# A change to a kernel

A Trainium2 kernel in raw Bass. Each change is traced through the code before it is run; then its result is given, and at the end why.

## The inputs

From the reference program:

~~~python
kernel_name = 'mk_flamingo_gated_d2_seqx_r2_f53e9f'
~~~

The reference program's inputs, by name, type and shape:

~~~text
x: float32 [8, 512, 512]
ctx_1024: float32 [8, 120, 512]
mask_BxS2_ik0: int32 [8, 120]
g_xattn: float32 [2]
g_ffn: float32 [2]
L0_xattn_W_q: float32 [512, 512]
L0_xattn_W_k: float32 [512, 512]
L0_xattn_W_v: float32 [512, 512]
L0_xattn_W_o: float32 [512, 512]
L0_ffn_Wc: float32 [512, 32, 4]
L0_ffn_bc: float32 [32, 4]
L0_ffn_W1: float32 [32, 4, 512, 32]
L0_ffn_b1: float32 [32, 4, 32]
L0_ffn_W2: float32 [32, 4, 512, 32]
L0_ffn_b2: float32 [32, 4, 512]
L1_xattn_Wq: float32 [512, 512]
L1_xattn_bq: float32 [512]
L1_xattn_Wk: float32 [512, 512]
L1_xattn_bk: float32 [512]
L1_xattn_Wv: float32 [512, 512]
L1_xattn_bv: float32 [512]
L1_xattn_Wo: float32 [512, 512]
L1_xattn_bo: float32 [512]
L1_ffn_W_r: float32 [512, 512]
L1_ffn_W_k: float32 [512, 512]
L1_ffn_W_v: float32 [512, 512]
L1_ffn_mu_r: float32 [512]
L1_ffn_mu_k: float32 [512]
~~~

## The kernel

This version passes the check below. Parts that the changes do not touch are left out, as marked.

~~~python
from contextlib import ExitStack
import concourse.bass as bass
import numpy as np
from concourse import mybir
ALU = mybir.AluOpType
ACT = mybir.ActivationFunctionType
AX = mybir.AxisListType
F32 = mybir.dt.float32
F32R = mybir.dt.float32r
I32 = mybir.dt.int32
P = 128
B, T, D = 8, 512, 512
S2 = 120
H, DK = 16, 32
C = D // P
NT = T // P
HJ = P // DK
ES, EF, G = 128, 32, 32
NG = B * T // G
GB = T // G
GT = P // G
NTILE = B * NT
EJ = P // EF
EK = ES // EJ
# ... lines 25 to 29 left out
def f(ap):
    return ap.bitcast(F32)
LN_STEPS = 4
class Steps:
    def __init__(self, eng, sem, base=0):
        self.eng, self.sem, self.base, self.n = eng, sem, base, 0
    def count(self, ins):
        ins.then_inc(self.sem, 1)
        self.n += 1
    def link(self, ins):
        self.count(ins)
        self.eng.wait_ge(self.sem, self.base + self.n)
def tools(nc, ctx):
    def sb(name, shape, dt=F32):
        return ctx.enter_context(nc.sbuf_tensor(name, shape, dt))
    def banks(*names):
        return {n: ctx.enter_context(nc.psum_tensor(n, [P, 512], F32)) for n in names}
    sems = []
    def sem(name):
        sems.append(nc.alloc_semaphore(name=name))
        return sems[-1]
    def clear():
        nc.clear_and_free_semaphores(sems)
        nc.all_engine_barrier()
    ctx.callback(clear)
    return sb, banks, sem
# ... lines 56 to 62 left out
        last = pe.matmul(out, al, bh, start=False, stop=(c == C - 1))
    return last
def keys_and_values(nc, ctx_t, weights, biases, mask, mask_t, x, kh_d, kl_d, v_d, xn_d):
    N = B * S2
    HALF = N // 2
    with ExitStack() as ctx:
        sb, banks, sem = tools(nc, ctx)
        raw = sb("kv_raw", [P, 4, C, D])
# ... lines 71 to 84 left out
        ps = banks("kv_p0", "kv_p1", "kv_p2", "kv_p3")
        NB = 4
        full = [sem(f"kv_full{i}") for i in range(NB)]
# ... lines 88 to 94 left out
        x_in, x_st = [sem(f"kv_x_in{i}") for i in range(2)], [sem(f"kv_x_st{i}") for i in range(2)]
        const, ve_done, rstd_done, xn_done = (sem("kv_" + s) for s in ("const", "ve_done", "rstd_done", "xn_done"))
        chain, pchain = sem("kv_chain"), sem("kv_pchain")
        bank = [ps[f"kv_p{i}"] for i in range(NB)]
# ... lines 99 to 309 left out
            def _(pe):
                for n, (lay, kind, u) in enumerate(units):
                    i = 2 * lay + (kind == "v")
                    if n:
                        pe.wait_ge(lo_done, C * (i + 2))
                    if n >= NB:
                        was, of, k = units[n - NB]
                        read_out = v_done if of == "v" else k_raw if was else k_lo
                        pe.wait_ge(read_out, k + 1 + (8 if of == "v" and was else 0))
                    if kind == "k":
                        m, half = u // 2, u % 2
                        cols = slice(half * HALF, (half + 1) * HALF)
                        last = three_passes(
                            pe, bank[n % NB][:, 0:HALF],
                            lambda c: (wh[:, i, c, m * P:(m + 1) * P], wl[:, i, c, m * P:(m + 1) * P]),
                            lambda c: (ch[:, c, cols], cl[:, c, cols]),
                            None if n else lambda c: pe.wait_ge(lo_done, C + c + 1))
                    else:
                        cols = slice(u * S2, (u + 1) * S2)
                        last = three_passes(pe, bank[n % NB][0:S2, :],
                                            lambda c: (ch[:, c, cols], cl[:, c, cols]),
                                            lambda c: (wh[:, i, c, :], wl[:, i, c, :]))
                    last.then_inc(full[n % NB], 1)
class Uses:
    def __init__(self, before, turn, last, after=(), first=None):
        self.before, self.turn, self.last, self.after = before, turn, last, after
        self.first = turn if first is None else first
# ... lines 337 to 349 left out
def attention(nc, lay, io):
    route, merge = lay == 0, lay == 1
    if route:
        S = Uses(["max"] * C + ["score"], ["score"] * 3 + ["bc"] + ["max"] * C + ["score"], ["score"] * 3 + ["bc"])
# ... lines 354 to 358 left out
    else:
        S = Uses(["ln1"] + ["max"] * C + ["score"], ["score"] * 3 + ["ln1", "bc"] + ["max"] * C + ["score"],
# ... lines 361 to 365 left out
    XS = 3 if merge else 2
    TQ = T // 4
    WV = (("w", W), ("v", V))
    TW = (("t", TB), ("w", W))
    with ExitStack() as ctx:
        sb, banks, sem = tools(nc, ctx)
# ... lines 372 to 377 left out
        xn = sb(n_("xn"), [P, NT, D])
# ... lines 379 to 389 left out
        part = sb(n_("part"), [P, 1])
# ... lines 391 to 402 left out
            chosen = sb(n_("chosen"), [P, NT, ES])
# ... lines 404 to 409 left out
            rp = sb(n_("rp"), [ES, NT, GT, D])
# ... lines 411 to 413 left out
        ps = banks(*(n_("b" + b) for b in names))
        bank = {k: ps[n_("b" + k)] for k in names}
        full, free = {k: sem(n_("full_" + k)) for k in names}, {k: sem(n_("free_" + k)) for k in names}
        x_in, x_st = sem(n_("x_in")), sem(n_("x_st"))
# ... lines 418 to 436 left out
        def turns(eng, turn, last=1):
# ... lines 438 to 444 left out
        with nc.Block() as block:
# ... lines 446 to 625 left out
                def turn(i):
                    last = last_turn(i)
                    if route and not first_turn(i):
                        power(i - 1)
                    if merge and not last:
                        power(i + 1)
                        add_bias(i + 1)
                    for g in range(C):
                        pool.wait_ge(a_hi, C * i + g + 1)
                        pool.tensor_tensor(atl[:, g], pvs[:, g], f(ath[:, g]), ALU.subtract).then_inc(a_lo, 1)
                    if merge and not last:
                        pool.wait_ge(full["m"], M.n(i, "sum", 0) + 1)
                        weigh_sums(i + 1)
# ... lines 639 to 642 left out
            def _(act):
# ... lines 644 to 648 left out
                def first_norm(i, cs):
                    for c in cs:
                        k, use = turned(i, c)
                        act.wait_ge(full[k], use + 1)
                        act.activation(xth[:, c], bank[k][:, :], ACT.Copy).then_inc(xt_hi, 1)
                def second_norm(i, cs):
                    for c in cs:
                        k, uses = TW[c % 2]
                        act.wait_ge(full[k], uses.n(i, "ln2", c // 2) + 1)
                        act.activation(ath[:, c], bank[k][:, :], ACT.Copy).then_inc(yt_hi, 1)
                def queries(i, ms):
                    for m in ms:
                        k, uses = WV[m % 2]
# ... lines 662 to 673 left out
                def high_parts(i):
                    hi, raw = ((wqh, raw_q), (woh, raw_o))[i]
# ... lines 676 to 747 left out
            def _(dve):
                steps = Steps(dve, dchain)
                def low_parts(i):
                    hi, lo, raw = ((wqh, wql, raw_q), (woh, wol, raw_o))[i]
# ... lines 752 to 757 left out
                def variance(steps, count, ins):
                    steps.link(ins)
                    steps.count(dve.memset(mark[:, NT:NT + 1], 0.0))
                    for t in range(NT):
                        ins = dve.bn_aggr(mv[:, t, :], stats[:, t, :])
# ... lines 763 to 773 left out
                def merged(steps, i, j, t):
                    k, uses = TW[t % 2]
# ... lines 776 to 794 left out
                def queries(j, ms):
                    for m in ms:
                        k = WV[m % 2][0]
                        dve.wait_ge(q_hi, C * j + m + 1)
                        src, dst = bank[k][:, :], ql[:, m]
                        if merge:
                            ins = dve.scalar_tensor_tensor(out=dst, in0=src, scalar=bq[:, m:m + 1], in1=f(qh[:, m]),
                                                           op0=ALU.add, op1=ALU.subtract)
                        else:
                            ins = dve.tensor_tensor(dst, src, f(qh[:, m]), ALU.subtract)
# ... lines 805 to 815 left out
                if merge:
# ... lines 817 to 819 left out
                    for t in range(NT):
                        ins = merged(steps, None, 0, t)
# ... lines 822 to 858 left out
                def turn(i):
# ... lines 860 to 871 left out
                    elif not last:
                        for t in range(NT):
                            ins = merged(steps, i, j, t)
# ... lines 875 to 897 left out
                    for t in range(NT):
                        k, uses = WV[t % 2]
# ... lines 900 to 907 left out
                        if route:
                            dve.wait_ge(free[k], uses.n(i, "o", t // 2) + 1)
                            ins = statistics(steps, xs[:, i % XS], t)
# ... lines 911 to 922 left out
            def _(pe):
                def first_norm(i, cs):
# ... lines 925 to 928 left out
                    for c in cs:
                        if merge:
                            k, use = f"s{c}", S.n(i, "ln1", 0)
                        else:
                            k, uses = TW[c % 2]
                            use = uses.n(i, "ln1", c // 2)
                        pe.wait_ge(free[k], use)
# ... lines 936 to 939 left out
                def second_norm(i, cs):
                    pe.wait_ge(normed, NT * i)
                    for c in cs:
                        k, uses = TW[c % 2]
                        pe.wait_ge(free[k], uses.n(i, "ln2", c // 2))
# ... lines 945 to 948 left out
                def first_ready(i):
                    def ready(c):
                        k, use = (f"s{c}", S.n(i, "ln1", 0)) if merge else \
                            (TW[c % 2][0], TW[c % 2][1].n(i, "ln1", c // 2))
                        pe.wait_ge(free[k], use + 1)
# ... lines 954 to 956 left out
                def queries(i, m):
                    k, uses = WV[m % 2]
                    pe.wait_ge(free[k], uses.n(i, "q", m // 2))
                    cols = slice(m * P, (m + 1) * P)
# ... lines 961 to 978 left out
                def scores(i, j, g):
                    use = S.n(i, "score", g - 1)
                    if g == 0:
                        pe.wait_ge(k_in, 16 * (j + 1))
                        for k, uses in WV:
                            pe.wait_ge(free[k], uses.n(i, "q", 1) + 1)
                    for b in range(HJ):
                        pe.wait_ge(free[f"s{b}"], use)
                    for n, rhs in enumerate((qh[:, g], ql[:, g], qh[:, g], mt[:, :])):
                        if g == 0 and n == 3:
                            pe.wait_ge(free["t"], TB.n(i, "mt", 0) + 1)
                        for b in range(HJ):
                            at = slice(b * DK, (b + 1) * DK)
                            lhs = kbd[at, g, b * S2:(b + 1) * S2] if n < 2 else (kl if n == 2 else mpick)[at, g, :]
                            ins = pe.matmul(bank[f"s{b}"][0:S2, :], lhs, rhs[at], start=(n == 0), stop=(n == 3))
                            if n == 3:
                                ins.then_inc(full[f"s{b}"], 1)
                def merge_tile(i, j, t):
                    k, uses = TW[t % 2]
                    if t == 0:
                        pe.wait_ge(permb_in, 16 * (j + 1))
                    pe.wait_ge(free[k], uses.n(i, "merge", t // 2))
                    out, cols = bank[k], slice(t * P, (t + 1) * P)
                    pe.matmul(out[:, :], permb[:, cols], b2h[:, :], start=True, stop=False, skip_group_check=True)
                    pe.matmul(out[:, :], permb[:, cols], b2l[:, :], start=False, stop=False, skip_group_check=True)
                    pe.wait_ge(rp_in[t], 16 * (j + 1))
                    for a in range(GT):
                        col = t * P + a * G
                        last = pe.matmul(out[a * G:(a + 1) * G, :], f(permb[:, col:col + G]), rp[:, t, a, :],
                                         start=False, stop=True, skip_group_check=True)
# ... lines 1009 to 1033 left out
                def choices(i):
                    pe.wait_ge(permed, i)
                    pe.wait_ge(free["t"], TB.n(i, "chosen", 0))
                    for t in range(NT):
                        last = pe.transpose(bank["t"][:, t * ES:(t + 1) * ES], perm[:, t * P:(t + 1) * P], ident[:, :])
                    last.then_inc(full["t"], 1)
                def turn(i):
                    last_, tail = last_turn(i), route and not first_turn(i)
                    merging = merge and not last_
                    def values(g):
                        for b in range(HJ):
                            pe.wait_ge(free[f"s{b}"], (S.n(i, "score", g - 1) if g else S.n(prior(i), "score", -1)) + 1)
                        if g == 0:
                            pe.wait_ge(free["m"], M.n(i, "sum", 0))
# ... lines 1048 to 1050 left out
                        for q in range(C):
                            for a in range(HJ):
                                ins = pe.matmul(bank["m"][a * DK:(a + 1) * DK, 0:TQ], sums[:, g, q, :],
                                                pr[:, (HJ * g + a) % RING, q * TQ:(q + 1) * TQ],
                                                start=(g == 0 and q == 0), stop=(g == C - 1 and q == C - 1),
                                                skip_group_check=True)
                        if g == C - 1:
                            ins.then_inc(full["m"], 1)
                        pe.wait_ge(free["v"], V.n(i, "pv", g))
                        for a in range(HJ):
                            h = HJ * g + a
                            ins = pe.matmul(bank["v"][a * DK:(a + 1) * DK, :], v[:, h * DK:(h + 1) * DK],
                                            pr[:, h % RING, :], start=True, stop=True)
                        ins.then_inc(full["v"], 1)
                    def spread(g):
                        k = f"s{g}"
                        pe.wait_ge(free[k], S.n(i, "bc", 0))
                        if g == 0:
                            pe.wait_ge(free["m"], M.n(i, "sum", 0) + 1)
                        for q in range(C):
                            ins = pe.matmul(bank[k][:, q * TQ:(q + 1) * TQ], bc[:, g, q, :], rx[:, :], start=True,
                                            stop=True)
                        ins.then_inc(full[k], 1)
# ... lines 1074 to 1076 left out
                    elif route and not last_:
# ... lines 1078 to 1083 left out
                    elif route and not last_:
# ... lines 1085 to 1101 left out
                    for g in range(C):
                        spread(g)
# ... lines 1104 to 1115 left out
                    for t in range(NT):
                        k, uses = WV[t % 2]
                        pe.wait_ge(free[k], uses.n(i, "o", t // 2))
                        out, cols = bank[k][:, :], slice(t * P, (t + 1) * P)
                        for m in range(C):
                            if t == 0:
                                pe.wait_ge(a_lo, C * i + m + 1)
                            pe.matmul(out, ath[:, m, cols], woh[:, m, :], start=(m == 0), stop=False)
                            pe.matmul(out, ath[:, m, cols], wol[:, m, :], start=False, stop=False)
                            ins = pe.matmul(out, atl[:, m, cols], woh[:, m, :], start=False, stop=(m == C - 1))
                            if m == C - 1:
                                ins.then_inc(full[k], 1)
                            if not last_:
                                if t < 2:
                                    max_tile(i, i + 1, 2 + t, m)
                                if t == NT - 1 and m == 0:
                                    max_rows(i)
                                if t == NT - 1 and m == 1:
                                    scores(i, i + 1, 0)
                turns(pe, turn)
                if route:
                    second_norm(B, range(C))
                    logits(B)
# ... lines 1139 to 1395 stand in the diff
        if c < 2:
            return 0 if i is None else i + 1
        return 0 if i is None else 3 * i + 1
    def out_use(i, t):
        return 3 * i + 1 + t // 2 + (0 if last_turn(i) else 1)
    last_turn = lambda i: isinstance(i, int) and i == B - 1
    with ExitStack() as ctx:
        sb, banks, sem = tools(nc, ctx)
        wh, wl = sb("f_wh", [P, 3, C, D], F32R), sb("f_wl", [P, 3, C, D], F32R)
        ident, mhalf = sb("f_ident", [P, P]), sb("f_mhalf", [P, NT])
        mu, gate = sb("f_mu", [P, 2, C]), sb("f_gate", [P, 1])
        x4 = sb("f_x4", [P, 4, NT, D])
        xn = sb("f_xn", [P, NT, D])
        stats, mv = sb("f_stats", [P, NT, 6]), sb("f_mv", [P, NT, 2])
        mark = sb("f_mark", [P, 1])
        ve, rstd = sb("f_ve", [P, NT]), sb("f_rstd", [P, NT])
        xt, dif = sb("f_xt", [P, C, T + 1]), sb("f_dif", [P, C, T])
        mix = sb("f_mix", [P, 2, 2, T])
        xm = [[sb(f"f_xm{a}{b}", [P, C, T], F32R) for b in "hl"] for a in "kr"]
        ka, kk = sb("f_ka", [P, 2, T]), sb("f_kk", [P, 2, T])
        kh, kl = sb("f_kh", [P, C, T], F32R), sb("f_kl", [P, C, T], F32R)
        th, tmp = sb("f_th", [P, NT, D]), sb("f_tmp", [P, 2, D])
        names = [f"f_{a}{b}" for a in "tkrv" for b in range(2)]
        bank = banks(*names)
        full, free = {k: sem(k + "_full") for k in names}, {k: sem(k + "_free") for k in names}
        w_in, c_in, x_in, x_st = [sem(f"f_w_in{i}") for i in range(3)], sem("f_c_in"), sem("f_x_in"), sem("f_x_st")
# ... lines 1422 to 1428 left out
        with nc.Block() as block:
            @block.sync
            def _(sp):
                def load_x(j):
                    sp.dma_start(x4[:, j % 4], io["x"][j].rearrange("(t p) d -> p t d", p=P)).then_inc(x_in, 16)
                load_x(0)
                for i in range(2):
                    sp.dma_start(mu[:, i, :], io["mu"][i]).then_inc(c_in, 16)
                sp.dma_start(gate[:, :], io["gate"].partition_broadcast(P)).then_inc(c_in, 16)
                for i in range(3):
                    sp.dma_start(raws[i], io["w"][i].rearrange("(c p) n -> p c n", p=P)).then_inc(w_in[i], 16)
                sp.wait_ge(x_in, 16)
                load_x(1)
                def turn(i):
                    if not isinstance(i, int):
                        sp.wait_ge(x_st, 16 * i)
                        sp.sem_inc(stored, 1)
                        sp.wait_ge(xn_done, NT * (i + 2))
                        load_x(i + 2)
                    sp.wait_ge(out_done, NT * (i + 1))
                    sp.dma_start(io["out"][i].rearrange("(t p) d -> p t d", p=P), x4[:, i % 4]).then_inc(x_st, 16)
                with sp.Fori(0, B - 2) as i:
                    turn(i)
                turn(B - 2)
                turn(B - 1)
                sp.wait_ge(x_st, 16 * B)
            @block.gpsimd
            def _(pool):
                steps = Steps(pool, fchain)
                steps.link(pool.memset(ident[:, :], 0.0))
                pool.affine_select(out=ident[:, :], in_=ident[:, :], compare_op=ALU.not_equal, fill=1.0, base=0,
                                   pattern=[[-1, P]], channel_multiplier=1)
                steps.link(pool.memset(mhalf[:, :], -0.5))
                pool.memset(xt[:, :, 0:1], 0.0)
                pool.drain().then_inc(const, 1)
                def power(j):
                    pool.wait_ge(ve_done, j + 1)
                    pool.tensor_tensor(rstd[:, :], ve[:, :], mhalf[:, :], ALU.pow).then_inc(rstd_done, 1)
                def mixes(j, a):
                    for c in range(C):
                        pool.wait_ge(mix_hi[a], C * j + c + 1)
                        pool.tensor_tensor(xm[a][1][:, c], mix[:, a, c % 2], f(xm[a][0][:, c]), ALU.subtract)\
                            .then_inc(mix_lo[a], 1)
                power(0)
                mixes(0, 0)
                mixes(0, 1)
                def turn(i):
                    if not last_turn(i):
                        power(i + 1)
                    for m in range(C):
                        pool.wait_ge(free[f"f_k{m % 2}"], 2 * i + m // 2 + 1)
                        if m >= 2:
                            pool.wait_ge(k_lo, C * i + m - 1)
                        pool.tensor_tensor(kk[:, m % 2], ka[:, m % 2], ka[:, m % 2], ALU.mult).then_inc(squared, 1)
                    if not last_turn(i):
                        mixes(i + 1, 0)
                        mixes(i + 1, 1)
                with pool.Fori(0, B - 1) as i:
                    turn(i)
                turn(B - 1)
            @block.scalar
            def _(act):
                def high_parts(i):
                    act.wait_ge(w_in[i], 16)
                    for c in range(C):
                        act.activation(wh[:, i, c], raws[i][:, c], ACT.Copy).then_inc(w_hi, 1)
# ... lines 1495 to 1498 left out
                def transposed(i):
                    for c, k in enumerate(TURN_BANK):
                        act.wait_ge(full[k], turned(i, c) + 1)
                        act.activation(xt[:, c, 1:T + 1], bank[k][:, :], ACT.Copy).then_inc(free[k], 1)
                def mixes(j, a, chunks=range(C)):
                    for c in chunks:
                        act.wait_ge(mixed[a], C * j + c + 1)
                        act.activation(xm[a][0][:, c], mix[:, a, c % 2], ACT.Copy).then_inc(mix_hi[a], 1)
# ... lines 1507 to 1511 left out
                def turn(i):
                    def relu(m):
# ... lines 1514 to 1516 left out
                        act.activation(ka[:, m % 2], bank[f"f_k{m % 2}"][:, :], ACT.Relu)\
# ... lines 1518 to 1537 left out
                with act.Fori(0, B - 1) as i:
                    turn(i)
                turn(B - 1)
            @block.vector
            def _(dve):
                def low_parts(i):
                    for c in range(C):
                        dve.wait_ge(w_hi, C * i + c + 1)
                        dve.tensor_tensor(wl[:, i, c], raws[i][:, c], f(wh[:, i, c]), ALU.subtract).then_inc(w_lo, 1)
                dve.wait_ge(const, 1)
                steps = Steps(dve, dchain)
                dve.wait_ge(gated, 1)
                steps.link(dve.tensor_scalar(gate[:, :], gate[:, :], 0.5, None, ALU.mult))
                def norm(steps, x, j):
                    steps.count(dve.memset(mark[:, :], 0.0))
                    for t in range(NT):
                        ins = dve.bn_stats(stats[:, t, :], x[:, t, :])
                    steps.link(ins)
                    steps.count(dve.memset(mark[:, :], 0.0))
                    for t in range(NT):
                        ins = dve.bn_aggr(mv[:, t, :], stats[:, t, :])
                    steps.link(ins)
                    dve.tensor_scalar(ve[:, :], mv[:, :, 1], EPS, None, ALU.add).then_inc(ve_done, 1)
                    dve.wait_ge(rstd_done, j + 1)
                    for t in range(NT):
                        dve.tensor_scalar(xn[:, t, :], x[:, t, :], mv[:, t, 0:1], rstd[:, t:t + 1],
                                          ALU.subtract, ALU.mult).then_inc(xn_done, 1)
                def mixes(steps, i, j, a):
                    for c in range(C):
                        if a == 0:
                            dve.wait_ge(free[TURN_BANK[c]], turned(i, c) + 1)
                            steps.link(dve.tensor_tensor(dif[:, c], xt[:, c, 1:T + 1], xt[:, c, 0:T], ALU.subtract))
                        if c >= 2:
                            dve.wait_ge(mix_lo[a], C * j + c - 1)
                        dve.scalar_tensor_tensor(out=mix[:, a, c % 2], in0=dif[:, c], scalar=mu[:, a, c:c + 1],
                                                 in1=xt[:, c, 0:T], op0=ALU.mult, op1=ALU.add).then_inc(mixed[a], 1)
                dve.wait_ge(x_in, 16)
# ... lines 1575 to 1582 left out
                def turn(i):
                    steps = Steps(dve, dchain, BEFORE + TURN * i)
                    if not last_turn(i):
                        dve.wait_ge(x_in, 16 * (i + 2))
                        norm(steps, x4[:, (i + 1) % 4], i + 1)
                    for m in range(C):
                        dve.wait_ge(k_hi, C * i + m + 1)
                        dve.wait_ge(squared, C * i + m + 1)
                        dve.tensor_tensor(kl[:, m], kk[:, m % 2], f(kh[:, m]), ALU.subtract).then_inc(k_lo, 1)
                    if not last_turn(i):
                        mixes(steps, i, i + 1, 0)
                        for k in range(2):
                            dve.wait_ge(full[f"f_r{k}"], 2 * i + 2)
                        mixes(steps, i, i + 1, 1)
                    for t in range(NT):
                        dve.wait_ge(free[f"f_r{t % 2}"], 2 * i + t // 2 + 1)
                        dve.wait_ge(full[f"f_v{t % 2}"], out_use(i, t) + 1)
                        dve.scalar_tensor_tensor(out=tmp[:, t % 2], in0=th[:, t], scalar=1.0,
                                                 in1=bank[f"f_v{t % 2}"][:, :], op0=ALU.add, op1=ALU.mult)\
                           .then_inc(free[f"f_v{t % 2}"], 1)
                        dve.wait_ge(free[f"f_v{t % 2}"], out_use(i, t) + 1)
                        xt_ = x4[:, i % 4, t]
                        dve.scalar_tensor_tensor(out=xt_, in0=tmp[:, t % 2], scalar=gate[:, 0:1], in1=xt_,
                                                 op0=ALU.mult, op1=ALU.add).then_inc(out_done, 1)
# ... lines 1607 to 1611 left out
            def _(pe):
# ... lines 1613 to 1652 left out
def build(nc, a, out):
# ... lines 1654 to 1669 left out
    experts(nc, dict(chosen=chosen_d, xn=xn_d.rearrange("b (t p) d -> (b t) p d", p=P), w1=a["w1"], b1=a["b1"], w2=a["w2"],
                     rp=rp_d))
# ... lines 1672 to 1675 left out
def kernel(**inputs):
# ... lines 1677 to 1680 left out
    arrays = dict(
# ... lines 1682 to 1685 left out
        w1=g["L0_ffn_W1"].reshape(ES, D, EF).transpose(1, 0, 2).reshape(D, ES * EF),
        b1=g["L0_ffn_b1"].reshape(EK, P).T,
        w2=g["L0_ffn_W2"].reshape(ES, D, EF).transpose(0, 2, 1).reshape(ES * EF, D),
# ... lines 1689 to 1703 left out
~~~

## The check

Each version is built for the chip and then run in the instruction-level simulator with its race detector on. The run must end, and the outputs must be finite and agree with the reference within bounds. A version can fail by a data race, a semaphore race, a deadlock, NaN or inf, wrong values, a read of memory that it has not written, or a refusal by the build. The simulator fills memory that was never written with NaN and refuses most reads of bytes that still belong to an earlier tile.

## Change 1, to the kernel above

~~~diff
--- before.py
+++ after.py
@@ -1139,257 +1139,201 @@
                     choices(B)
 def experts(nc, io):
     XQ = NTILE // 4
-    NG4, NW = 4, 2
-    WG = EK // 4
-    with ExitStack() as outer:
-        inner = outer.enter_context(nc.sbuf_tensor("e_inner", [P, EK, NG], F32))
-        with ExitStack() as ctx:
-            sb, banks, sem = tools(nc, ctx)
-            bd = sb("e_bd", [P, NTILE, ES * GT], F32R)
-            gt = sb("e_gt", [P, ES, NG])
-            raw = sb("e_raw", [P, 2, XQ, P])
-            xh, xl = sb("e_xh", [P, NTILE, P], F32R), sb("e_xl", [P, NTILE, P], F32R)
-            w1 = sb("e_w1", [P, ES, EF])
-            b1 = sb("e_b1", [P, EK])
-            gmask = sb("e_gmask", [P, GT])
-            chosen = inner[:, :, :]
-            ON_POOL = [n for n in range(NTILE) if n % 3 == 2]
-            def spread(eng, n, done):
-                eng.tensor_tensor(bd[:, n].rearrange("p (e g) -> p e g", g=GT),
-                                  chosen[:, n].unsqueeze(2).broadcast_to([P, ES, GT]),
-                                  gmask[:, :].unsqueeze(1).broadcast_to([P, ES, GT]), ALU.mult).then_inc(done, 1)
-            names = [f"e_g{i}" for i in range(NG4)] + [f"e_h{i}" for i in range(NW)]
-            bank = banks(*names)
-            full, free = {k: sem(k + "_full") for k in names}, {k: sem(k + "_free") for k in names}
-            raw_in, w1_in, b1_in = [sem(f"e_raw_in{i}") for i in range(2)], sem("e_w1_in"), sem("e_b1_in")
-            chosen_in = [sem(f"e_chosen_in{i}") for i in range(4)]
-            chain, masked, bd_pool, bd_dve = sem("e_chain"), sem("e_masked"), sem("e_bd_pool"), sem("e_bd_dve")
-            x_hi, x_lo, init = sem("e_x_hi"), sem("e_x_lo"), sem("e_init")
-            GU, WU = NTILE // NG4, WG // NW
-            with nc.Block() as block:
-                @block.sync
-                def _(sp):
-                    def load_tokens(c, q):
-                        sp.dma_start(raw[:, q % 2], io["xn"][q * XQ:(q + 1) * XQ].rearrange("n p d -> p n d")[
-                            :, :, bass.ds(c * P, P)]).then_inc(raw_in[q % 2], 16)
-                    def load_choices(q):
-                        sp.dma_start(chosen[:, q * XQ:(q + 1) * XQ], io["chosen"][:, q * XQ:(q + 1) * XQ])\
-                          .then_inc(chosen_in[q], 16)
-                    def load_w1(c):
-                        sp.dma_start(w1[:, :, :], io["w1"][bass.ds(c * P, P), :].rearrange(
-                            "p (e f) -> p e f", f=EF)).then_inc(w1_in, 16)
-                    load_tokens(0, 0)
-                    load_choices(0)
-                    load_tokens(0, 1)
-                    for q in range(1, 4):
-                        load_choices(q)
-                    sp.dma_start(b1[:, :], io["b1"]).then_inc(b1_in, 16)
-                    for q in range(2, 4):
-                        sp.wait_ge(x_lo, q - 1)
-                        load_tokens(0, q)
-                    load_w1(0)
-                    with sp.Fori(0, C - 1) as c:
-                        for q in range(4):
-                            sp.wait_ge(x_lo, 4 * c + q + 3)
-                            load_tokens(c + 1, q)
-                        for w in range(NW):
-                            sp.wait_ge(full[f"e_h{w}"], WU * (c + 1))
-                        load_w1(c + 1)
-                @block.scalar
-                def _(act):
-                    def turn(c, tiles):
-                        for g in range(NG4):
-                            act.wait_ge(full[f"e_g{g}"], GU * c)
-                        for q in range(4):
-                            act.wait_ge(raw_in[q % 2], 16 * (2 * c + q // 2 + 1))
-                            act.activation(xh[:, q * XQ:(q + 1) * XQ], raw[:, q % 2], ACT.Copy).then_inc(x_hi, 1)
-                            if isinstance(c, int):
-                                gathered(c, [n for n in tiles if q and n // XQ == q - 1])
-                        if isinstance(c, int):
-                            gathered(c, [n for n in tiles if n // XQ == 3])
-                        else:
-                            for w in range(NW):
-                                act.wait_ge(full[f"e_h{w}"], WU * c)
-                            gathered(c, tiles)
-                    def gathered(c, tiles):
-                        for n in tiles:
-                            k = n % NG4
-                            act.wait_ge(full[f"e_g{k}"], GU * c + n // NG4 + 1)
-                            act.activation(gt[:, :, n * GT:(n + 1) * GT],
-                                           bank[f"e_g{k}"][:, :].rearrange("p (e g) -> p e g", g=GT), ACT.Copy)\
-                               .then_inc(free[f"e_g{k}"], 1)
-                    turn(0, range(NTILE))
-                    with act.Fori(1, C) as c:
-                        turn(c, range(0, NTILE, 2))
-                @block.gpsimd
-                def _(pool):
-                    steps = Steps(pool, chain)
-                    steps.link(pool.memset(gmask[:, :], 0.0))
-                    for a in range(GT):
-                        steps.link(pool.memset(gmask[a * G:(a + 1) * G, a:a + 1], 1.0))
-                    pool.drain().then_inc(masked, 1)
-                    def low_part(c, q):
-                        pool.wait_ge(x_hi, 4 * c + q + 1)
-                        pool.tensor_tensor(xl[:, q * XQ:(q + 1) * XQ], raw[:, q % 2],
-                                           f(xh[:, q * XQ:(q + 1) * XQ]), ALU.subtract).then_inc(x_lo, 1)
-                    for q in range(4):
-                        low_part(0, q)
-                        pool.wait_ge(chosen_in[q], 16)
-                        for n in range(q * XQ, (q + 1) * XQ):
-                            if n in ON_POOL:
-                                spread(pool, n, bd_pool)
-                    with pool.Fori(1, C) as c:
-                        for q in range(4):
-                            low_part(c, q)
-                @block.vector
-                def _(dve):
-                    dve.wait_ge(masked, 1)
-                    for n in range(NTILE):
-                        if n % XQ == 0:
-                            dve.wait_ge(chosen_in[n // XQ], 16)
-                        if n not in ON_POOL:
-                            spread(dve, n, bd_dve)
-                    dve.wait_ge(b1_in, 16)
-                    dve.wait_ge(bd_dve, NTILE - len(ON_POOL))
-                    dve.wait_ge(bd_pool, len(ON_POOL))
-                    dve.tensor_copy(inner[:, :, :], b1[:, :].unsqueeze(2).broadcast_to([P, EK, NG])).then_inc(init, 1)
-                    dve.wait_ge(init, 1)
-                    def turn(c, tiles):
-                        for w in range(NW):
-                            dve.wait_ge(full[f"e_h{w}"], WU * c)
-                        for n in tiles:
-                            k = n % NG4
-                            dve.wait_ge(full[f"e_g{k}"], GU * c + n // NG4 + 1)
-                            dve.tensor_copy(gt[:, :, n * GT:(n + 1) * GT],
-                                            bank[f"e_g{k}"][:, :].rearrange("p (e g) -> p e g", g=GT))\
-                               .then_inc(free[f"e_g{k}"], 1)
-                        for w in range(WG):
-                            k = w % NW
-                            dve.wait_ge(full[f"e_h{k}"], WU * c + w // NW + 1)
-                            part = inner[:, 4 * w:4 * w + 4, :]
-                            dve.tensor_tensor(part, bank[f"e_h{k}"][:, :].rearrange("p (k n) -> p k n", n=NG), part,
-                                              ALU.add).then_inc(free[f"e_h{k}"], 1)
-                    turn(0, ())
-                    with dve.Fori(1, C) as c:
-                        turn(c, range(1, NTILE, 2))
-                @block.tensor
-                def _(pe):
-                    with pe.Fori(0, C) as c:
-                        for n in range(NTILE):
-                            k = n % NG4
-                            if n % XQ == 0:
-                                pe.wait_ge(x_lo, 4 * c + n // XQ + 1)
-                            if n in ON_POOL:
-                                pe.wait_ge(bd_pool, ON_POOL.index(n) + 1)
-                            else:
-                                pe.wait_ge(bd_dve, n + 1 - sum(m < n for m in ON_POOL))
-                            pe.wait_ge(free[f"e_g{k}"], GU * c + n // NG4)
-                            pe.matmul(bank[f"e_g{k}"][:, :], xh[:, n, :], bd[:, n, :], start=True, stop=False)
-                            pe.matmul(bank[f"e_g{k}"][:, :], xl[:, n, :], bd[:, n, :], start=False, stop=True)\
-                              .then_inc(full[f"e_g{k}"], 1)
-                        pe.wait_ge(w1_in, 16 * (c + 1))
-                        for k in range(NG4):
-                            pe.wait_ge(free[f"e_g{k}"], GU * (c + 1))
-                        for w in range(WG):
-                            k = w % NW
-                            pe.wait_ge(free[f"e_h{k}"], WU * c + w // NW)
-                            for b in range(4):
-                                for a in range(EJ):
-                                    e = (4 * w + b) * EJ + a
-                                    ins = pe.matmul(bank[f"e_h{k}"][a * EF:(a + 1) * EF, b * NG:(b + 1) * NG],
-                                                    w1[:, e, :], gt[:, e, :], start=True, stop=True,
-                                                    skip_group_check=True)
-                            ins.then_inc(full[f"e_h{k}"], 1)
-        with ExitStack() as ctx:
-            sb, banks, sem = tools(nc, ctx)
-            diag = sb("o_diag", [P, 2, 4, EJ, NG])
-            w2 = sb("o_w2", [P, 2, 4, D])
-            out = sb("o_out", [NG, 4, EJ, D])
-            names = [f"o_p{i}" for i in range(8)]
-            bank = banks(*names)
-            full, free = [sem(k + "_full") for k in names], [sem(k + "_free") for k in names]
-            w2_in, out_st = [sem(f"o_w2_in{i}") for i in range(2)], [sem(f"o_out_st{i}") for i in range(4)]
-            zero, diag_done = sem("o_zero"), sem("o_diag_done")
-            NE = 16
-            TURNS = WG // 2
-            with nc.Block() as block:
-                @block.sync
-                def _(sp):
-                    def load(g, s, first):
-                        if not first:
-                            for k in range(8):
-                                sp.wait_ge(full[k], 4 * (g // 2) + 2 * s)
-                        sp.dma_start(w2[:, s], io["w2"].rearrange("(k p) d -> p k d", p=P)[:, bass.ds(g * 4, 4)])\
-                          .then_inc(w2_in[s], 16)
-                    for s in range(2):
-                        sp.dma_start(w2[:, s], io["w2"].rearrange("(k p) d -> p k d", p=P)[:, s * 4:s * 4 + 4])\
-                          .then_inc(w2_in[s], 16)
-                    def turn(u, last):
-                        for s in range(2):
-                            for q in range(4):
-                                for k in range(4):
-                                    sp.wait_ge(free[(4 * q + k) % 8], 4 * u + 2 * s + q // 2 + 1)
-                                sp.dma_start(io["rp"][:, bass.ds(u * 2 * NE + s * NE + 4 * q, 4), :], out[:, q])\
-                                  .then_inc(out_st[q], 16)
-                            if not last:
-                                for k in range(8):
-                                    sp.wait_ge(full[k], 4 * u + 2 * s + 2)
-                                sp.dma_start(w2[:, s], io["w2"].rearrange("(k p) d -> p k d", p=P)[
-                                    :, bass.ds(u * 8 + 8 + s * 4, 4)]).then_inc(w2_in[s], 16)
-                    with sp.Fori(0, TURNS - 1) as u:
-                        turn(u, False)
-                    turn(TURNS - 1, True)
-                    for q in range(4):
-                        sp.wait_ge(out_st[q], 16 * WG)
-                def read_out(eng, copy, u, s, parity):
-                    for e in range(parity, NE, 2):
-                        k, q = e % 8, e // 4
-                        eng.wait_ge(full[k], 4 * u + 2 * s + e // 8 + 1)
-                        if e % 4 == parity:
-                            eng.wait_ge(out_st[q], 16 * (2 * u + s))
-                        copy(out[:, q, e % 4], bank[names[k]][:, :]).then_inc(free[k], 1)
-                @block.gpsimd
-                def _(pool):
-                    pool.memset(diag[:, :, :, :, :], 0.0).then_inc(zero, 1)
-                @block.scalar
-                def _(act):
-                    with act.Fori(0, TURNS) as u:
-                        for s in range(2):
-                            read_out(act, lambda o, x: act.activation(o, x, ACT.Copy), u, s, 0)
-                @block.vector
-                def _(dve):
-                    dve.wait_ge(zero, 1)
-                    def spread(u, s):
+    WG, WE = EK // 4, 4 * EJ
+    SETS, TS = NTILE // 4, 4
+    RB, RO, KS, RW = 6, 6, 8, 6
+    EARLY = 2
+    with ExitStack() as ctx:
+        sb, banks, sem = tools(nc, ctx)
+        inner = sb("e_inner", [P, EK, NG])
+        gt = [sb(f"e_gt{i}", [P, ES, NG]) for i in range(2)]
+        xc = sb("e_xc", [P, 2, NTILE, P])
+        w1, b1 = sb("e_w1", [P, RW, WE, EF]), sb("e_b1", [P, EK])
+        chosen = sb("e_chosen", [P, NTILE, ES])
+        out = gt[0][:, :, :].rearrange("p e n -> p (e n)")[:, 0:RO * EJ * D].rearrange("p (q e d) -> p q e d", q=RO, e=EJ)
+        w2 = xc[:, :, :, :].rearrange("p s n d -> p s (n d)").rearrange("p s (k d) -> p s k d", d=D)
+        gnames, hnames = [f"e_g{i}" for i in range(RB)], [f"e_h{i}" for i in range(2)]
+        ps = banks(*gnames, *hnames)
+        gbank, hbank = [ps[k] for k in gnames], [ps[k] for k in hnames]
+        g_full, g_free = [sem(f"e_g_full{i}") for i in range(RB)], [sem(f"e_g_free{i}") for i in range(RB)]
+        h_full, h_free = [sem(f"e_h_full{i}") for i in range(2)], [sem(f"e_h_free{i}") for i in range(2)]
+        x_in = [[sem(f"e_x_in{i}{q}") for q in range(4)] for i in range(2)]
+        chosen_in, w1_in, b1_in = [sem(f"e_chosen_in{q}") for q in range(4)], [sem(f"e_w1_in{w}") for w in range(RW)], \
+            sem("e_b1_in")
+        relued = sem("e_relued")
+        w2_in, out_st = [sem(f"e_w2_in{i}") for i in range(2)], [sem(f"e_out_st{i}") for i in range(RO)]
+        def use(n, a):
+            u = 4 * n + a
+            return u % RB, u // RB
+        def uses(b, n):
+            return len(range(b, 4 * n, RB))
+        def on_act(s, a):
+            return a < 2 or (a == 2 and s % 2 == 0)
+        def first_result(k):
+            return SETS * C + k
+        with nc.Block() as block:
+            @block.sync
+            def _(sp):
+                def load_tokens(c, q):
+                    sp.dma_start(xc[:, c % 2, q * XQ:(q + 1) * XQ], io["xn"][q * XQ:(q + 1) * XQ].rearrange(
+                        "n p d -> p n d")[:, :, c * P:(c + 1) * P]).then_inc(x_in[c % 2][q], 16)
+                def load_choices(q):
+                    sp.dma_start(chosen[:, q * XQ:(q + 1) * XQ], io["chosen"][:, q * XQ:(q + 1) * XQ])\
+                      .then_inc(chosen_in[q], 16)
+                def load_w1(r):
+                    c, w = r // WG, r % WG
+                    sp.dma_start(w1[:, r % RW], io["w1"][c * P:(c + 1) * P, w * WE * EF:(w + 1) * WE * EF].rearrange(
+                        "p (e f) -> p e f", f=EF)).then_inc(w1_in[r % RW], 16)
+                def load_w2(g):
+                    sp.dma_start(w2[:, g % 2], io["w2"].rearrange("(k p) d -> p k d", p=P)[:, g * KS:(g + 1) * KS])\
+                      .then_inc(w2_in[g % 2], 16)
+                for q in range(4):
+                    load_tokens(0, q)
+                    load_choices(q)
+                sp.dma_start(b1[:, :], io["b1"]).then_inc(b1_in, 16)
+                for w in range(RW):
+                    load_w1(w)
+                for q in range(4):
+                    load_tokens(1, q)
+                for c in range(C):
+                    for s in range(SETS):
+                        for a in range(4):
+                            b, n = use(SETS * c + s, a)
+                            sp.wait_ge(g_full[b], n + 1)
+                        if s % 2 and c + 2 < C:
+                            load_tokens(c + 2, s // 2)
+                        if s == SETS - 1 and c + 2 >= C:
+                            load_w2(c + 2 - C)
+                        if c:
+                            sp.wait_ge(h_full[s % 2], (SETS * (c - 1) + s) // 2 + 1)
+                            load_w1(WG * (c - 1) + s + RW)
+                for k in range(EK):
+                    for a in range(EJ):
+                        b, n = use(first_result(k), a)
+                        sp.wait_ge(g_free[b], n + 1)
+                    sp.dma_start(io["rp"][:, EJ * k:EJ * (k + 1), :], out[:, k % RO]).then_inc(out_st[k % RO], 16)
+                    if k % KS == KS - 1 and k // KS + 2 < EK // KS:
+                        load_w2(k // KS + 2)
+                for q in range(RO):
+                    sp.wait_ge(out_st[q], 16 * len(range(q, EK, RO)))
+            def gathered(c, s, a):
+                b, _ = use(SETS * c + s, a)
+                return gt[c % 2][:, :, :].rearrange("p e (t g) -> p g e t", g=GT)[:, a, :, TS * s:TS * (s + 1)], \
+                    gbank[b][:, :].rearrange("p (t e) -> p e t", t=TS)
+            @block.scalar
+            def _(act):
+                def results(k):
+                    if k >= RO:
+                        act.wait_ge(out_st[k % RO], 16 * (k // RO))
+                    for a in (0, 1):
+                        b, n = use(first_result(k), a)
+                        act.wait_ge(g_full[b], n + 1)
+                        act.activation(out[:, k % RO, a], gbank[b][:, :], ACT.Copy).then_inc(g_free[b], 1)
+                for c in range(C):
+                    for s in range(SETS):
+                        for a in range(4):
+                            if on_act(s, a):
+                                b, n = use(SETS * c + s, a)
+                                act.wait_ge(g_full[b], n + 1)
+                                dst, src = gathered(c, s, a)
+                                act.activation(dst, src, ACT.Copy).then_inc(g_free[b], 1)
+                for w in range(WG):
+                    part = inner[:, 4 * w:4 * w + 4, :]
+                    act.wait_ge(h_free[w % 2], (WG * (C - 1) + w) // 2 + 1)
+                    act.activation(part, part, ACT.Relu).then_inc(relued, 1)
+                    if w >= EARLY:
+                        results(w - EARLY)
+                for k in range(WG - EARLY, EK):
+                    results(k)
+            @block.vector
+            def _(dve):
+                def results(k):
+                    if k >= RO:
+                        dve.wait_ge(out_st[k % RO], 16 * (k // RO))
+                    for a in (2, 3):
+                        b, n = use(first_result(k), a)
+                        dve.wait_ge(g_full[b], n + 1)
+                        dve.tensor_copy(out[:, k % RO, a], gbank[b][:, :]).then_inc(g_free[b], 1)
+                def add(c, w):
+                    part = inner[:, 4 * w:4 * w + 4, :]
+                    dve.wait_ge(h_full[w % 2], (WG * c + w) // 2 + 1)
+                    src = hbank[w % 2][:, :].rearrange("p (k n) -> p k n", n=NG)
+                    if c == 0:
+                        before = b1[:, 4 * w:4 * w + 4].unsqueeze(2).broadcast_to([P, 4, NG])
+                        if w == 0:
+                            dve.wait_ge(b1_in, 16)
+                    else:
+                        before = part
+                    dve.tensor_tensor(part, src, before, ALU.add).then_inc(h_free[w % 2], 1)
+                for c in range(C + 1):
+                    for s in range(SETS):
+                        for a in range(4):
+                            if c < C and not on_act(s, a):
+                                b, n = use(SETS * c + s, a)
+                                dve.wait_ge(g_full[b], n + 1)
+                                dst, src = gathered(c, s, a)
+                                dve.tensor_copy(dst, src).then_inc(g_free[b], 1)
+                        if c:
+                            add(c - 1, s)
+                        if c == C and s >= EARLY:
+                            results(s - EARLY)
+                for k in range(WG - EARLY, EK):
+                    results(k)
+            @block.tensor
+            def _(pe):
+                def gather(c, s):
+                    if c == 0 and s % 2 == 0:
+                        pe.wait_ge(chosen_in[s // 2], 16)
+                    if s % 2 == 0:
+                        pe.wait_ge(x_in[c % 2][s // 2], 16 * (c // 2 + 1))
+                    for a in range(4):
+                        b, n = use(SETS * c + s, a)
+                        pe.wait_ge(g_free[b], n)
+                    for t in range(TS):
+                        for a in range(4):
+                            rows = slice(a * G, (a + 1) * G)
+                            b, _ = use(SETS * c + s, a)
+                            ins = pe.matmul(gbank[b][:, t * ES:(t + 1) * ES], xc[rows, c % 2, TS * s + t, :],
+                                            chosen[rows, TS * s + t, :], start=True, stop=True)
+                            if t == TS - 1:
+                                ins.then_inc(g_full[b], 1)
+                def hidden(c, w):
+                    if w == 0:
+                        for b in range(RB):
+                            pe.wait_ge(g_free[b], uses(b, SETS * (c + 1)))
+                    r = WG * c + w
+                    pe.wait_ge(w1_in[r % RW], 16 * (r // RW + 1))
+                    pe.wait_ge(h_free[w % 2], (WG * c + w) // 2)
+                    for b in range(4):
                         for a in range(EJ):
-                            rows = slice(a * EF, (a + 1) * EF)
-                            dve.tensor_scalar(diag[rows, s, :, a, :], inner[rows, bass.ds(u * 8 + s * 4, 4), :], 0.0,
-                                              None, ALU.max).then_inc(diag_done, 1)
-                    spread(0, 0)
-                    def turn(u, last):
-                        for s in range(2):
-                            if s == 0:
-                                for k in range(8):
-                                    dve.wait_ge(full[k], 4 * u)
-                                spread(u, 1)
-                            elif not last:
-                                for k in range(8):
-                                    dve.wait_ge(full[k], 4 * u + 2)
-                                spread(u + 1, 0)
-                            read_out(dve, dve.tensor_copy, u, s, 1)
-                    with dve.Fori(0, TURNS - 1) as u:
-                        turn(u, False)
-                    turn(TURNS - 1, True)
-                @block.tensor
-                def _(pe):
-                    with pe.Fori(0, TURNS) as u:
-                        for s in range(2):
-                            pe.wait_ge(diag_done, EJ * (2 * u + s + 1))
-                            pe.wait_ge(w2_in[s], 16 * (u + 1))
-                            for e in range(NE):
-                                k = e % 8
-                                pe.wait_ge(free[k], 4 * u + 2 * s + e // 8)
-                                pe.matmul(bank[names[k]][:, :], diag[:, s, e // EJ, e % EJ, :], w2[:, s, e // EJ, :],
-                                          start=True, stop=True).then_inc(full[k], 1)
+                            e = (4 * w + b) * EJ + a
+                            ins = pe.matmul(hbank[w % 2][a * EF:(a + 1) * EF, b * NG:(b + 1) * NG],
+                                            w1[:, r % RW, b * EJ + a, :], gt[c % 2][:, e, :], start=True, stop=True,
+                                            skip_group_check=True)
+                    ins.then_inc(h_full[w % 2], 1)
+                def results(k):
+                    if k % 4 == 0:
+                        pe.wait_ge(relued, k // 4 + 1)
+                    if k % KS == 0:
+                        pe.wait_ge(w2_in[k // KS % 2], 16 * (k // KS // 2 + 1))
+                    for a in range(EJ):
+                        b, n = use(first_result(k), a)
+                        pe.wait_ge(g_free[b], n)
+                    for a in range(EJ):
+                        rows = slice(a * EF, (a + 1) * EF)
+                        b, _ = use(first_result(k), a)
+                        pe.matmul(gbank[b][:, :], inner[rows, k, :], w2[rows, k // KS % 2, k % KS, :], start=True,
+                                  stop=True).then_inc(g_full[b], 1)
+                for c in range(C + 1):
+                    for s in range(SETS):
+                        if c < C:
+                            gather(c, s)
+                        if c:
+                            hidden(c - 1, s)
+                        if c == C and s >= EARLY:
+                            results(s - EARLY)
+                for k in range(WG - EARLY, EK):
+                    results(k)
 def feed_forward(nc, io):
     TURN_BANK = ("f_t0", "f_t1", "f_v0", "f_v1")
     def turned(i, c):
~~~

### Trace

1. The hunk, in order.
   - Constants: SETS=8, TS=4, RB=6, RO=6, KS=8, RW=6, EARLY=2, with WG=8 and WE=16. These join C=4, EK=32, EJ=4, NTILE=32 and XQ=8.
   - Buffers: `inner`, two `gt`, `xc`, `w1` as a ring of 6, `b1` and `chosen`. `out` is a view of `gt[0]`, and `w2` is a view of `xc`. `bd`, `gmask`, `xh`/`xl`, `raw` and `diag` go, together with both blocks.
   - PSUM: six banks e_g and two banks e_h. Semaphores: g_full/g_free, h_full/h_free, x_in[2][4], chosen_in[4], w1_in[6], b1_in, relued, w2_in[2], out_st[6].
   - Sync: unrolled loads and stores. Scalar and Vector: gathered copies, adds, relu and results. Tensor: gather, hidden and results. The gpsimd block is gone.

2. Space per partition in bytes:
   - inner 32·128·4 = 16384
   - gt 2·65536 = 131072
   - xc 2·32·128·4 = 32768
   - w1 6·16·32·4 = 12288
   - b1 128
   - chosen 16384

   The sum is 209024. The Trainium skill's SBUF page gives about 208 KiB usable on trn2, so about 3,800 bytes remain. PSUM takes 8 banks of 8. The view `out` needs 6·4·512 = 12288 elements of 16384. The view `w2` has 4096 elements per slot = 8·512. All fit.

3. Gather banks: `u = 4 * n + a; return u % RB, u // RB`. Set 0 uses banks 0-3, set 1 uses 4, 5, 0, 1, set 2 uses 2-5. Could two row tiles meet in one bank? Within a set the four banks differ. Across sets bank 0 goes from a=0 (u=0) to a=2 (u=6), and `pe.wait_ge(g_free[b], n)` with n=1 holds the second until the copy of the first is done. Each tile t fills its own 128 columns with start=True and stop=True, so a cleared bit costs no sum. Closed.

4. Engines on the copies. On even s, ACT takes a=0,1,2 and DVE takes a=3; on odd s each takes two. Every u is copied once and frees its bank once. The operands are partition, e, t: three dimensions, fp32, PSUM to SBUF, legal for both engines. `uses(b, 8(c+1))` counts every use of bank b up to chunk c, so hidden(c, 0) starts only after all of `gt[c % 2]` is written.

5. Is `gt[c % 2]` overwritten under hidden(c-2)? PE order is gather(c,s), hidden(c-1,s). Gather(2,0) follows hidden(0,7), and the copy into gt[0] waits on g_full from gather(2,0). The tensor engine page says MATMULs complete in program order, so hidden(0,7) has finished. `out` in gt[0] is first written for results(0), after hidden(2,7), while hidden(3,·) reads gt[1]. Closed by g_full.

6. Token reloads. `if s % 2 and c + 2 < C: load_tokens(c + 2, s // 2)` follows the waits for both sets 2q and 2q+1. Slot reuse gives x_in[c%2][q] values 16 and 32, matching `16 * (c // 2 + 1)`. load_w2(0) is issued at c=2, s=7 into slot 0, whose last reader gather(2,7) has filled its banks. load_w2(1) at c=3, s=7 does the same for slot 1. Later w2 loads come after g_free for the last k of the group. Closed.

7. Adds and relu. `dve.wait_ge(h_full[w % 2], (WG * c + w) // 2 + 1)`: w=0, c=0 waits for 1; w=7, c=3 waits for 31//2+1 = 16. PE waits for h_free at (8c+w)//2 before overwriting the bank. That count includes add(c-1,w), so the read of `part` on DVE is also ordered through PE. For c=0 `before` is b1, with `dve.wait_ge(b1_in, 16)` first. Relu waits for h_free at 12 + w//2 + 1, which is exactly add(3,w). Closed.

8. The w1 ring. Consumer: `r = WG * c + w` and `pe.wait_ge(w1_in[r % RW], 16 * (r // RW + 1))`, with c=0..3 and w=0..7, so r runs 0..31. Producer: `for w in range(RW): load_w1(w)` gives r=0..5, and then, inside `for c in range(C)`, `if c:` gives `load_w1(WG * (c - 1) + s + RW)`.
   - c=1: s=0 loads r=6, s=7 loads r=13.
   - c=2: r=14..21.
   - c=3: s=0 loads r=22, s=7 loads r=16+7+6 = 29.

   Is the reuse itself ordered? Load r=6 replaces r=0 after `h_full[0] >= 1`, which is hidden(0,0); load r=29 replaces r=23 after h_full[1] >= 23//2+1 = 12, hidden(2,7). Order is sound.

   Are all 32 loaded? The producer makes 6 + 24 = 30 loads. r=30 and r=31 have none: the Sync loop ends at c=3, while PE and DVE run `range(C + 1)` and reach hidden(3,·) in trip c=4.

9. Consequence by hand. Slot 0 gets r=0, 6, 12, 18, 24: five loads, final value 80. hidden(3,6) has r=30, slot 0, and waits for 16·(5+1) = 96. hidden(3,5) has r=29, slot 5, loads 5, 11, 17, 23, 29 = 80, and waits for 16·(4+1) = 80, which passes. So PE completes hidden(3,0..5) and stops at hidden(3,6). No other line increments w1_in; after its c loop Sync issues only stores to `rp` and load_w2.

10. Could anything still free PE? Before the stop PE has issued results(0)..results(3), at s=2..5. Sync stores k=0..3 and then waits on g_free for k=4, whose matmuls come after hidden(3,6). DVE waits in add(3,6) for h_full[0] = 30//2+1 = 16 and has 15. ACT waits at w=6 for h_free[0] = 16. All four queues stand still.

11. Remaining places. results(k) on PE waits `relued >= k // 4 + 1`; for k=0..3 that is 1, reached from relu(0), which ACT issues before any result. Row tiles a=0..3 write four different banks, and reuse waits on g_free. Output slot reuse waits `out_st[k % RO]` at 16·(k//6). No earlier race or unwritten read appears in these.

12. Weighing. Space, bank order and buffer reuse close. The missing loads r=30 and r=31 do not depend on the schedule: the wait for 96 on w1_in[0] can never be met with a final 80. The unloaded weights are not read, since the wait stands in front of the matmuls. The forecast is a hang in the experts phase at hidden(3,6).

Verdict before the run: it deadlocks (chance of passing: 2 in 100).

### Result

The version deadlocked.

~~~text
DeadlockException: Deadlock detected!
simulate(): machine quiescent with 17 timeline(s) still parked — deadlock:
  core 0 I-4809: parked on SemWait { wait: SyncWait { sync_type: semaphore, id: 106, ant_name: Some("e_g_free0"), wait_mode: sem_ge_imm, wait_value: Some(25), wait_reg: None }, receive_overhead_ns: 0 }
  core 0 I-5146: parked on SemWait { wait: SyncWait { sync_type: semaphore, id: 114, ant_name: Some("e_h_free0"), wait_mode: sem_ge_imm, wait_value: Some(16), wait_reg: None }, receive_overhead_ns: 8 }
  core 0 I-5463: parked on SemWait { wait: SyncWait { sync_type: semaphore, id: 112, ant_name: Some("e_h_full0"), wait_mode: sem_ge_imm, wait_value: Some(16), wait_reg: None }, receive_overhead_ns: 7 }
[cut]
~~~

## Trying a fix

Steps 8 to 10 found this: loads r=30 and r=31 are missing. The waits for `e_g_free0` at 25, `e_h_free0` at 16 and `e_h_full0` at 16 match Sync at k=4, ACT's relu and DVE's add(3,6). The cut list hides PE's line.

~~~diff
--- before.py
+++ after.py
@@ -1208,4 +1208,7 @@
                             sp.wait_ge(h_full[s % 2], (SETS * (c - 1) + s) // 2 + 1)
                             load_w1(WG * (c - 1) + s + RW)
+                for s in range(WG - RW):
+                    sp.wait_ge(h_full[s % 2], (SETS * (C - 1) + s) // 2 + 1)
+                    load_w1(WG * (C - 1) + s + RW)
                 for k in range(EK):
                     for a in range(EJ):
~~~

The two added trips wait for h_full at 13 on each bank, which is hidden(3,0) and hidden(3,1), the last readers of slots 0 and 1. Loads r=30 and r=31 then bring w1_in[0] and w1_in[1] to 96. Neither wait depends on a store, so Sync cannot block itself. The risk left is in the result phase, which the hang hid; its bank, slot and `relued` counts agree on paper. Chance of passing: 88 in 100.

The patched version passed the check.

The run confirms that the two loads and their waits let the check end, with no second fault behind the hang; the patched version was not run on a chip. It cures the fault and gives up nothing of the change. Running Sync's loop over `range(C + 1)` with guards would serve too. The forecast calls hidden(3,0) and hidden(3,1) "the last readers of slots 0 and 1"; hidden(3,6) and hidden(3,7) read them later.

## Why change 1 failed

The code's own count decides the case: each slot's final semaphore value has to reach the largest value waited for. Before the change, `load_w1(0)` and the loop `sp.Fori(0, C - 1)` gave C loads for the C trips of the tensor queue. A chip would hang too, since no increment exists that could meet the wait; the Trainium skill's page on hangs names unsatisfiable semaphore waits as a usual cause.

The trace in hindsight. The forecast of the trace was right, and steps 8 and 9 decided it. Step 10 placed the three printed waits correctly before the run. The steps on space, bank order, buffer reuse and relu order (2 to 7 and 11) rested on printed lines. The patched version keeps all of those lines and adds only the two loads with their waits, so its pass settles those doubts for the simulator.

To carry over. When a buffer becomes a ring that is filled ahead of its reader, count the loads issued against the last index consumed, and compare each slot's final semaphore value with the largest value waited for.
